# Third stage (output projection, router, experts): the next chunk's preparation moved to earlier expert steps on all four compute engines

A Trainium2 kernel in raw Bass, reviewed for correctness before it was run.

## The reference

~~~python
import numpy as np
import jax
import jax.numpy as jnp
def _softmax(x, axis=-1):
    return jax.nn.softmax(x, axis=axis)
def _gelu(x):
    return jax.nn.gelu(x, approximate=True)
def _silu(x):
    return jax.nn.silu(x)
def _sigmoid(x):
    return jax.nn.sigmoid(x)
def _layernorm(x, axis=-1, eps=1e-05):
    m = jnp.mean(x, axis=axis, keepdims=True)
    v = jnp.var(x, axis=axis, keepdims=True)
    return (x - m) / jnp.sqrt(v + eps)
def _scatter_add(tgt, idx, src, axis=0):
    return tgt.at[idx].add(src)
def _segment_sum(src, seg, n):
    return jax.ops.segment_sum(src, seg, n)
kernel_name = 'mk_sandwich_d1_jaxref_r8_531cce'
def setup_inputs(seed: int=0):
    np.random.seed(seed)
    _w = jnp.asarray
    def _L0_attn_setup():
        import jax, jax.numpy as jnp
        import numpy as np
        import math
        B, S, E = (2, 256, 128)
        H, DC, DR = (16, 32, 128)
        HD = E // H
        def _linear_params(key, din, dout):
            k1, k2 = jax.random.split(key)
            bound = 1.0 / math.sqrt(din)
            w = jax.random.uniform(k1, (din, dout), minval=-bound, maxval=bound, dtype=jnp.float32)
            b = jax.random.uniform(k2, (dout,), minval=-bound, maxval=bound, dtype=jnp.float32)
            return (w, b)
        def _gelu(x):
            return jax.nn.gelu(x, approximate=False)
        def _rope_cos_sin(seq_len, d_rope):
            inv_freq = 1.0 / 10000.0 ** (jnp.arange(0, d_rope, 2, dtype=jnp.float32) / d_rope)
            t = jnp.arange(seq_len, dtype=jnp.float32)
            freqs = t[:, None] * inv_freq[None, :]
            emb = jnp.concatenate([freqs, freqs], axis=-1)
            return (jnp.cos(emb), jnp.sin(emb))
        def _apply_rope(x, cos, sin):
            d = x.shape[-1]
            x1, x2 = (x[..., :d // 2], x[..., d // 2:])
            rot = jnp.concatenate([-x2, x1], axis=-1)
            return x * cos + rot * sin
        key = jax.random.key(seed)
        ks = jax.random.split(key, 10)
        x = jax.random.normal(ks[0], (B, S, E), dtype=jnp.float32)
        wq, bq = _linear_params(ks[1], E, DC)
        wqc, bqc = _linear_params(ks[2], DC, E - DR)
        wqr, bqr = _linear_params(ks[3], E, DR)
        wkv, bkv = _linear_params(ks[4], E, DC)
        wkr, bkr = _linear_params(ks[5], E, DR)
        wkc, bkc = _linear_params(ks[6], DC, E - DR)
        wv, bv = _linear_params(ks[7], DC, E)
        wo, bo = _linear_params(ks[8], E, E)
        return dict(x=x, wq=wq, bq=bq, wqc=wqc, bqc=bqc, wqr=wqr, bqr=bqr, wkv=wkv, bkv=bkv, wkr=wkr, bkr=bkr, wkc=wkc, bkc=bkc, wv=wv, bv=bv, wo=wo, bo=bo)
    _L0_attn_in = _L0_attn_setup()
    def _L0_ffn_setup():
        import jax, jax.numpy as jnp
        import numpy as np
        EPS = 1e-05
        LN_EPS = 1e-05
        NUM_EXPERTS = 8
        TOP_K = 2
        HIDDEN = 128
        INTER = 256
        def _swiglu(x, wg, wu, wd):
            return jax.nn.silu(x @ wg) * (x @ wu) @ wd
        key = jax.random.key(seed)
        ks = jax.random.split(key, 10)
        B, S, H, I, E = (8, 512, HIDDEN, INTER, NUM_EXPERTS)
        std_h = 1.0 / np.sqrt(H)
        std_i = 1.0 / np.sqrt(I)
        return {'x': jax.random.normal(ks[0], (B, S, H), dtype=jnp.float32), 'ln_scale': jnp.ones((H,), dtype=jnp.float32), 'ln_bias': jnp.zeros((H,), dtype=jnp.float32), 'gate_w': jax.random.normal(ks[1], (E, H), dtype=jnp.float32) * 0.01, 'Wg': jax.random.normal(ks[2], (E, H, I), dtype=jnp.float32) * std_h, 'Wu': jax.random.normal(ks[3], (E, H, I), dtype=jnp.float32) * std_h, 'Wd': jax.random.normal(ks[4], (E, I, H), dtype=jnp.float32) * std_i, 'sWg': jax.random.normal(ks[5], (H, I), dtype=jnp.float32) * std_h, 'sWu': jax.random.normal(ks[6], (H, I), dtype=jnp.float32) * std_h, 'sWd': jax.random.normal(ks[7], (I, H), dtype=jnp.float32) * std_i}
    _L0_ffn_in = _L0_ffn_setup()
    _d = {'L0_attn_x': _L0_attn_in['x'], 'L0_attn_wq': _L0_attn_in['wq'], 'L0_attn_bq': _L0_attn_in['bq'], 'L0_attn_wqc': _L0_attn_in['wqc'], 'L0_attn_bqc': _L0_attn_in['bqc'], 'L0_attn_wqr': _L0_attn_in['wqr'], 'L0_attn_bqr': _L0_attn_in['bqr'], 'L0_attn_wkv': _L0_attn_in['wkv'], 'L0_attn_bkv': _L0_attn_in['bkv'], 'L0_attn_wkr': _L0_attn_in['wkr'], 'L0_attn_bkr': _L0_attn_in['bkr'], 'L0_attn_wkc': _L0_attn_in['wkc'], 'L0_attn_bkc': _L0_attn_in['bkc'], 'L0_attn_wv': _L0_attn_in['wv'], 'L0_attn_bv': _L0_attn_in['bv'], 'L0_attn_wo': _L0_attn_in['wo'], 'L0_attn_bo': _L0_attn_in['bo'], 'L0_ffn_ln_scale': _L0_ffn_in['ln_scale'], 'L0_ffn_ln_bias': _L0_ffn_in['ln_bias'], 'L0_ffn_gate_w': _L0_ffn_in['gate_w'], 'L0_ffn_Wg': _L0_ffn_in['Wg'], 'L0_ffn_Wu': _L0_ffn_in['Wu'], 'L0_ffn_Wd': _L0_ffn_in['Wd'], 'L0_ffn_sWg': _L0_ffn_in['sWg'], 'L0_ffn_sWu': _L0_ffn_in['sWu'], 'L0_ffn_sWd': _L0_ffn_in['sWd']}
    _x0 = _d['L0_attn_x']
    _d['L0_attn_x'] = jax.random.normal(jax.random.fold_in(jax.random.key(seed), 1), (4, 1024, 128), dtype=_x0.dtype)
    del _x0
    return _d
def reference(L0_attn_x, L0_attn_wq, L0_attn_bq, L0_attn_wqc, L0_attn_bqc, L0_attn_wqr, L0_attn_bqr, L0_attn_wkv, L0_attn_bkv, L0_attn_wkr, L0_attn_bkr, L0_attn_wkc, L0_attn_bkc, L0_attn_wv, L0_attn_bv, L0_attn_wo, L0_attn_bo, L0_ffn_ln_scale, L0_ffn_ln_bias, L0_ffn_gate_w, L0_ffn_Wg, L0_ffn_Wu, L0_ffn_Wd, L0_ffn_sWg, L0_ffn_sWu, L0_ffn_sWd):
    def _L0_attn_ref(x, wq, bq, wqc, bqc, wqr, bqr, wkv, bkv, wkr, bkr, wkc, bkc, wv, bv, wo, bo):
        import jax, jax.numpy as jnp
        import numpy as np
        import math
        B, S, E = (2, 256, 128)
        H, DC, DR = (16, 32, 128)
        HD = E // H
        def _linear_params(key, din, dout):
            k1, k2 = jax.random.split(key)
            bound = 1.0 / math.sqrt(din)
            w = jax.random.uniform(k1, (din, dout), minval=-bound, maxval=bound, dtype=jnp.float32)
            b = jax.random.uniform(k2, (dout,), minval=-bound, maxval=bound, dtype=jnp.float32)
            return (w, b)
        def _gelu(x):
            return jax.nn.gelu(x, approximate=False)
        def _rope_cos_sin(seq_len, d_rope):
            inv_freq = 1.0 / 10000.0 ** (jnp.arange(0, d_rope, 2, dtype=jnp.float32) / d_rope)
            t = jnp.arange(seq_len, dtype=jnp.float32)
            freqs = t[:, None] * inv_freq[None, :]
            emb = jnp.concatenate([freqs, freqs], axis=-1)
            return (jnp.cos(emb), jnp.sin(emb))
        def _apply_rope(x, cos, sin):
            d = x.shape[-1]
            x1, x2 = (x[..., :d // 2], x[..., d // 2:])
            rot = jnp.concatenate([-x2, x1], axis=-1)
            return x * cos + rot * sin
        b, s, _ = x.shape
        cq = _gelu(x @ wq + bq)
        q_c = cq @ wqc + bqc
        q_r = x @ wqr + bqr
        ckv = _gelu(x @ wkv + bkv)
        k_r = x @ wkr + bkr
        k_c = ckv @ wkc + bkc
        v = (ckv @ wv + bv).reshape(b, s, H, HD).transpose(0, 2, 1, 3)
        cos, sin = _rope_cos_sin(s, DR)
        q_r = _apply_rope(q_r, cos, sin)
        k_r = _apply_rope(k_r, cos, sin)
        q = _gelu(jnp.concatenate([q_c, q_r], axis=-1)).reshape(b, s, H, HD).transpose(0, 2, 1, 3)
        k = _gelu(jnp.concatenate([k_c, k_r], axis=-1)).reshape(b, s, H, HD).transpose(0, 2, 1, 3)
        scale = 1.0 / math.sqrt(HD)
        scores = jnp.einsum('bhqd,bhkd->bhqk', q, k) * scale
        causal = jnp.triu(jnp.ones((s, s), dtype=bool), k=1)
        scores = jnp.where(causal[None, None], -jnp.inf, scores)
        attn = jax.nn.softmax(scores, axis=-1)
        out = jnp.einsum('bhqk,bhkd->bhqd', attn, v)
        out = out.transpose(0, 2, 1, 3).reshape(b, s, E)
        return out @ wo + bo
    def _L0_ffn_ref(x, ln_scale, ln_bias, gate_w, Wg, Wu, Wd, sWg, sWu, sWd):
        import jax, jax.numpy as jnp
        import numpy as np
        EPS = 1e-05
        LN_EPS = 1e-05
        NUM_EXPERTS = 8
        TOP_K = 2
        HIDDEN = 128
        INTER = 256
        def _swiglu(x, wg, wu, wd):
            return jax.nn.silu(x @ wg) * (x @ wu) @ wd
        B, S, H = x.shape
        xf = x.reshape(-1, H)
        mu = jnp.mean(xf, axis=-1, keepdims=True)
        var = jnp.var(xf, axis=-1, keepdims=True)
        xn = (xf - mu) * jax.lax.rsqrt(var + LN_EPS) * ln_scale + ln_bias
        logits = xn @ gate_w.T
        probs = jax.nn.softmax(logits, axis=-1)
        tk_probs, tk_idx = jax.lax.top_k(probs, TOP_K)
        tk_probs = tk_probs / (jnp.sum(tk_probs, axis=-1, keepdims=True) + EPS)
        onehot = tk_idx[..., None] == jnp.arange(NUM_EXPERTS)[None, None, :]
        w = jnp.sum(tk_probs[..., None] * onehot.astype(tk_probs.dtype), axis=1)
        out = _swiglu(xf, sWg, sWu, sWd)
        for e in range(NUM_EXPERTS):
            out = out + w[:, e:e + 1] * _swiglu(xf, Wg[e], Wu[e], Wd[e])
        return out.reshape(B, S, H)
    x = L0_attn_x
    x = x + _layernorm(_L0_attn_ref(_layernorm(x, axis=-1), L0_attn_wq, L0_attn_bq, L0_attn_wqc, L0_attn_bqc, L0_attn_wqr, L0_attn_bqr, L0_attn_wkv, L0_attn_bkv, L0_attn_wkr, L0_attn_bkr, L0_attn_wkc, L0_attn_bkc, L0_attn_wv, L0_attn_bv, L0_attn_wo, L0_attn_bo), axis=-1)
    x = x + _layernorm(_L0_ffn_ref(_layernorm(x, axis=-1), L0_ffn_ln_scale, L0_ffn_ln_bias, L0_ffn_gate_w, L0_ffn_Wg, L0_ffn_Wu, L0_ffn_Wd, L0_ffn_sWg, L0_ffn_sWu, L0_ffn_sWd), axis=-1)
    return x
_drawn_inputs = setup_inputs
def setup_inputs(seed=0):
    import zlib
    import numpy as np
    out = dict(_drawn_inputs(seed))
    spreads = {'L0_ffn_ln_scale': (1.0, 0.2), 'L0_ffn_ln_bias': (0.0, 0.1)}
    factors = {'L0_attn_bqr': 14.865, 'L0_attn_bkr': 19.197}
    for name, (base, spread) in spreads.items():
        noise = np.random.default_rng([zlib.crc32(name.encode()), seed]).standard_normal(out[name].shape)
        drawn = base * np.exp(spread * noise) if base else spread * noise
        out[name] = jnp.asarray(drawn.astype(out[name].dtype))
    for name, factor in factors.items():
        out[name] = (out[name] * factor).astype(out[name].dtype)
    return out
~~~

## The kernel before

This version passed the check below.

Parts that the change does not touch are left out, as marked.

~~~python
from contextlib import ExitStack
import numpy as np
import concourse.bass as bass
from concourse import mybir
F32 = mybir.dt.float32
F32R = mybir.dt.float32r
BF16 = mybir.dt.bfloat16
ALU = mybir.AluOpType
ACT = mybir.ActivationFunctionType
AX_X = mybir.AxisListType.X
P = 128
B, S, E = 4, 1024, 128
H, HD = 16, 8
DC = 32
NE, INTER = 8, 256
EPS = 1e-5
SCALE = HD ** -0.5
NEG = -3.0e38
CT = 512
NT = CT // P
CHUNKS = B * S // CT
PAIRS = CHUNKS // 2
GH = 4
NG = H // GH
G = B * NG
QT = S // P
VW = HD + 1
ROWS = 9 * HD
MROWS = ROWS + 3
KROWS = 96
PAIR_OF_ONES = float(np.array([0x3F803F80], np.uint32).view(np.float32)[0])
DMA = 16
def exists(i, n):
    return not isinstance(i, int) or 0 <= i < n
def wait(eng, sem, value):
# ... lines 36 to 51 left out
STEPS = [
# ... lines 53 to 63 left out
NS = len(STEPS)
HALF0 = 3
PTN = 4
LAG = 2
DIAGS = [[col for kt, q0, n, col in segs if q0 == kt * P] for _, segs in STEPS]
DIAG_UNTIL = [sum(len(d) for d in DIAGS[:s + 1]) for s in range(NS)]
NDIAG = DIAG_UNTIL[-1]
HEAD_ITEMS = [[(7, 0)], [(6, 0)], [(5, 0)], [(4, 0)], [(3, 0), (0, CT)], [(2, 0), (1, CT)]]
MAX_ITEMS = [(hh, tiles) for hh in range(GH) for tiles in HEAD_ITEMS]
NM = len(MAX_ITEMS)
EARLY = 8
# ... lines 75 to 91 left out
N_FIRST = NM + 2 + EARLY
N_ITEMS = NM + 2 + 2
# ... lines 94 to 102 left out
def block_kernel(nc, x_d, wq_d, wqs_d, bq_d, wk_d, wks_d, bk_d, wkv_d, bkv_d, wv_d, bv_d, wo_d, bo_d,
                 zero_d, lns_d, lnb_d, gate_d, wg_d, wu_d, wd_d, swg_d, swu_d, swd_d, cos_d, sin_d, rev_d, out_d):
    qd = nc.dram_tensor("q_parts", (B, E, 3, S), BF16, kind="Internal").ap()
    kd = nc.dram_tensor("k_parts", (B, 3, E, 3, S), BF16, kind="Internal").ap()
    vd = nc.dram_tensor("v_ones", (B, P, QT, H * VW), F32, kind="Internal").ap()
    ad = nc.dram_tensor("attn", (B, NG, 2, P, NT, GH * HD), F32, kind="Internal").ap()
    wd = nc.dram_tensor("route", (2, NT * NE, P), F32, kind="Internal").ap()
    x_v = x_d.rearrange("b (h t p) e -> b h p t e", h=2, p=P)
    out_v = out_d.rearrange("b (h t p) e -> b h p t e", h=2, p=P)
    with ExitStack() as top:
        ps = top.enter_context(nc.psum_tensor("ps", [P, 8, CT], F32))
        psw = ps[:, :, :].rearrange("p b n -> p (b n)")
        def sb(stack, name, shape, dt=F32):
            return stack.enter_context(nc.sbuf_tensor(name, shape, dt))
        def sem(stack, name):
            return stack.enter_context(nc.semaphore(name))
# ... lines 119 to 130 left out
        RING = NG
# ... lines 132 to 136 left out
        IN_DMAS = 8
# ... lines 138 to 144 left out
        LATE = 11
# ... lines 146 to 171 left out
        with ExitStack() as one:
# ... lines 173 to 214 left out
            NSTORE = 7
            W_DMAS = 15
            B_XT, B_C, B_V = 0, 5, 6
            block = one.enter_context(nc.Block())
            @block.sync
            def _(sp):
# ... lines 221 to 237 left out
                def pair(j):
                    for p in range(2):
                        if exists(j + 1, PAIRS):
                            load(j + 1, p)
                        if exists(2 * j + p - 1, CHUNKS):
                            store(j - 1 + p, 1 - p)
                peeled(sp, PAIRS, pair)
# ... lines 245 to 252 left out
            def _(pool):
# ... lines 254 to 264 left out
                nc.gpsimd.affine_select(out=mask[:, S - P:], in_=mask[:, S - P:], compare_op=ALU.is_ge, fill=NEG, base=0,
                                        pattern=[[-1, P]], channel_multiplier=1).then_inc(mask_ok, 1)
                def root(c, p):
                    pool.wait_ge(ln, 3 * c + 3)
                    wait(pool, xn_ok, c - 1)
# ... lines 270 to 275 left out
                def part_low(c, p, i):
                    pool.wait_ge(mid_ok, 2 * c + i + 1)
                    nc.gpsimd.tensor_tensor(parts[:, p, i, 2], rest[:, p, i], parts[:, p, i, 1],
                                            ALU.subtract).then_inc(low_ok, 1)
                root(0, 0)
                root(1, 1)
                pool.wait_ge(rstd_ok, 2)
                fill_qr(0)
                pool.wait_ge(qr_zeros, 1)
                def pair(j):
                    for p in range(2):
                        c = 2 * j + p
                        if exists(c - 1, CHUNKS):
                            part_rest(c - 1, 1 - p, 1)
                            part_low(c - 1, 1 - p, 0)
                            part_low(c - 1, 1 - p, 1)
                        if exists(c + 2, CHUNKS):
                            root(c + 2, p)
                        part_rest(c, p, 0)
                peeled(pool, PAIRS, pair)
# ... lines 296 to 302 left out
            def _(act):
# ... lines 304 to 327 left out
                def pair(j):
                    for p in range(2):
# ... lines 330 to 332 left out
                        act.activation(ckvT[0:DC, p], ps[0:DC, B_C], ACT.Gelu, bias=b_kv[:]).then_inc(ckv_ok, 1)
                        if exists(c - 1, CHUNKS):
                            part_mid(c - 1, 1 - p, 0)
                            part_mid(c - 1, 1 - p, 1)
                        if exists(c + 1, CHUNKS):
                            keep_xT(c + 1, 1 - p)
                        wait(act, stored[p], DMA * NSTORE * j)
# ... lines 340 to 353 left out
            def _(dve):
# ... lines 355 to 370 left out
                def pair(j):
                    for p in range(2):
                        c = 2 * j + p
                        if exists(c + 1, CHUNKS):
                            normalize(c + 1, 1 - p)
                        at = slice(p * CT, (p + 1) * CT)
                        wait(dve, gelu_ok, 4 * c - 4)
                        for i in range(4):
# ... lines 379 to 384 left out
                            if i % 2:
                                dve.wait_ge(rope, 4 * c + i + 1)
                                nc.vector.tensor_tensor(direct[:, p, i // 2], direct[:, p, i // 2],
                                                        turned[:, i // 2], ALU.add).then_inc(added, 1)
                        if exists(c + 2, CHUNKS):
                            stats(j + 1, p)
                peeled(dve, PAIRS, pair)
                fill_kr(1)
            @block.tensor
            def _(pe):
# ... lines 395 to 404 left out
                def pair(j):
                    for p in range(2):
# ... lines 407 to 410 left out
                        for i, w in enumerate((w_q, w_qs, w_k, w_ks)):
                            wait(pe, rope, 4 * (c - 1) + 1 + i)
                            nc.tensor.matmul(ps[:, 1 + i], w[:], xnT[:, p], start=True, stop=True).then_inc(proj, 1)
                        if exists(c + 1, CHUNKS):
                            turn(c + 1, 1 - p)
                        pe.wait_ge(ckv_ok, c + 1)
# ... lines 417 to 422 left out
        with ExitStack() as two:
# ... lines 424 to 446 left out
            B_S, B_O = 4, 6
            NEG_DMAS = 2
# ... lines 449 to 462 left out
            def _(sp):
# ... lines 464 to 477 left out
                def body(g, b, r, slots):
                    if exists(g + 2, G):
                        load(*shifted(b, r, 2))
                    for item in [i for slot in slots for i in slot]:
# ... lines 482 to 494 left out
            def _(pool):
# ... lines 496 to 513 left out
                def body(g, b, r, slots):
                    for s in range(NS):
                        if DIAGS[s]:
                            wait_apart(pool, exp_ok, GH * NS * g + GH * (s + 1), passed_pool)
                        for col in DIAGS[s]:
                            tile = expT[:, (NS * r + s) % PTN, :, col:col + P]
                            nc.gpsimd.affine_select(out=tile, in_=tile, compare_op=ALU.is_ge, fill=0.0, base=0,
                                                    pattern=[[0, GH], [1, P]], channel_multiplier=-1).then_inc(masked, 1)
                        if s in (HALF0, HALF0 + 3) and exists(g + 1, G):
                            f = int(s > HALF0)
                            split_neg(g + 1, (r + 1) % 2, f, used_after(g, "max", 1, NM // 2 * (f + 1) - 1))
                batches(pool, body)
            @block.scalar
            def _(act):
                def keep_out(g, half):
                    act.wait_ge(pv_done, NS * g + (HALF0, NS)[half])
                    if exists(g - 1, G):
                        act.wait_ge(wide_used, used_after(g, "out", -1, 1) if half else used_after(g - 1, "out", 0, 0))
                    act.activation(oT[:, half], ps[:, B_O + half], ACT.Copy).then_inc(oT_ok, 1)
                def body(g, b, r, slots):
                    for s in range(NS):
                        width = sum(n for _, _, n, _ in STEPS[s][1])
                        wait(act, pv_done, NS * g + s - PTN + 1)
                        for hh in range(GH):
                            n = GH * NS * g + GH * s + hh
                            act.wait_ge(score_ready, n + 1)
                            act.activation(expT[:, (NS * r + s) % PTN, hh, 0:width], ps[:, B_S + hh % 2, 0:width],
                                           ACT.Exp, scale=SCALE).then_inc(exp_ok, 1)
                        if s == LAG and exists(g - 1, G):
                            keep_out(g - 1, 1)
                        if s == HALF0 + LAG:
# ... lines 545 to 551 left out
            def _(dve):
# ... lines 553 to 557 left out
                def item(n, odd, kind, g, bb, rr, which):
# ... lines 559 to 571 left out
                    elif kind == "neg":
                        if exists(g - 1, G):
                            pb, pr = shifted(bb, rr, -1)
                            dve.wait_ge(neg_in[pr][which], NEG_DMAS * DMA * (pb + 1))
# ... lines 576 to 595 left out
            def _(pe):
# ... lines 597 to 620 left out
                def product(g, r, s, part):
# ... lines 622 to 632 left out
                    for i, (kt, q0, n, col) in list(enumerate(pieces))[slice(0, cut) if part == 0 else slice(cut, None)]:
                        at = q0 - CT * half
                        for hh in range(GH):
                            last = nc.tensor.matmul(
                                ps[32 * hh:32 * hh + VW, B_O + half, at:at + n], vr[:, r, kt, hh * VW:(hh + 1) * VW],
                                expT[:, (NS * r + s) % PTN, hh, col:col + n], start=first and i == 0,
                                stop=end and i == len(pieces) - 1)
                    if part == (len(pieces) > 1):
                        last.then_inc(pv_done, 1)
                def product_behind(g, r, s, part):
                    if s >= LAG:
                        product(g, r, s - LAG, part)
                    elif exists(g - 1, G):
                        product(g - 1, (r - 1) % NG, s - LAG + NS, part)
                for k, i in enumerate(wide_items(-1)[0]):
                    item(k, k % 2, *item_of(-1, NG - 1, i))
                pe.wait_ge(zeroed, 1)
                def body(g, b, r, slots):
                    k = 0
                    for s in range(NS):
                        for hh in range(GH):
                            n = GH * NS * g + GH * s + hh
                            if s == 0 and hh % 2 == 0:
                                pe.wait_ge(neg_in[r][hh // 2], NEG_DMAS * DMA * (b + 1))
                            wait(pe, exp_ok, n - 1)
# ... lines 658 to 674 left out
        with ExitStack() as three:
# ... lines 676 to 711 left out
            padded = sem(three, "padded")
            pre = sem(three, "pre")
            pre_rstd = sem(three, "pre_rstd")
            pre_pe = sem(three, "pre_pe")
            pre_act = sem(three, "pre_act")
            post = sem(three, "post")
            post_rstd = sem(three, "post_rstd")
            xf_lo_ok = sem(three, "xf_lo_ok")
            y_ready = sem(three, "y_ready")
# ... lines 721 to 727 left out
            CHUNK_DMAS = NG + 1
            NX = NE + 1
            NH = 2 * NX
            (Y_PRE, LN_Y, X_MID, LN_X, LN_F, LG_MAX, LG_SUB, PICK) = (1, 5, 6, 10, 14, 15, 16, 36)
            K_PRE = PICK
            B_ACC, B_A, B_B, B_C = 4, 5, 6, 7
# ... lines 734 to 742 left out
            def _(sp):
                def load(j, p):
                    c = 2 * j + p
                    wait(sp, pre, K_PRE * (c - 2) + X_MID)
                    wait(sp, pre_pe, 6 * (c - 2) + 1)
                    for hg in range(NG):
                        sp.dma_start(at3[:, p, :, hg * GH * HD:(hg + 1) * GH * HD],
                                     at_row(ad, j)[hg, p]).then_inc(chunk_in[p], DMA)
                    sp.dma_start(x3[:, p], at_row(x_v, j)[p]).then_inc(chunk_in[p], DMA)
                def spread_w(j, p):
                    c = 2 * j + p
                    sp.wait_ge(pre_act, 5 * c + 5)
                    sp.dma_start(wd[p], wT[:]).then_inc(w_out, DMA)
                    wait_apart(sp, w_out, DMA * (c + 1), passed_sp)
                    wait(sp, hw_ok, 2 * NE * (c - 1))
                    for e in range(NE):
                        sp.dma_start(w_all[:, p, e, :].rearrange("q (t n) -> q t n", n=P),
                                     wd[p].rearrange("(t e) n -> e t n", e=NE)[e].partition_broadcast(P)
                                     ).then_inc(w_in3[p], DMA)
                def store(j, p):
                    c = 2 * j + p
                    sp.wait_ge(post, 5 * c + 5)
                    sp.dma_start(at_row(out_v, j)[p], yo[:, p]).then_inc(y_out[p], DMA)
                def before():
                    load(0, 0)
                    load(0, 1)
                    spread_w(0, 0)
                def body(c, j, p):
                    if exists(c - 1, CHUNKS):
                        store(j - 1 + p, 1 - p)
                    if exists(c + 1, CHUNKS):
                        spread_w(j + p, 1 - p)
                    if exists(c + 2, CHUNKS):
                        load(j + 1, p)
                def after():
                    store(PAIRS - 1, 1)
                    for p in range(2):
                        sp.wait_ge(y_out[p], DMA * PAIRS)
                steps3(sp, before, body, after)
            @block.gpsimd
            def _(pool):
                def root(ready, count, k, done):
                    pool.wait_ge(ready, count)
                    nc.gpsimd.tensor_tensor(rstd[:, k], ve[:, k], neghalf[:], ALU.pow).then_inc(done, 1)
                def weigh(c, j, p, s):
                    for i in range(2):
                        n = NH * c + 2 * s + i
                        pool.wait_ge(h_ok, n + 1)
                        if i == 0:
                            pool.wait_ge(w_in3[p], DMA * (NE * j + NE))
                        nc.gpsimd.tensor_tensor(hu[:, (2 * s + i + 2 * p) % 4], hu[:, (2 * s + i + 2 * p) % 4],
                                                w_all[:, p, s - 1], ALU.mult).then_inc(hw_ok, 1)
                def before():
                    for k in range(3):
                        root(pre, (4, 9, 13)[k], k, pre_rstd)
                def body(c, j, p):
                    for s in range(NX):
                        if s > 0:
                            weigh(c, j, p, s)
                        if s == 1:
                            if exists(c - 1, CHUNKS):
                                root(post, 5 * (c - 1) + 3, 3, post_rstd)
                            if exists(c + 1, CHUNKS):
                                root(pre, K_PRE * (c + 1) + 4, 0, pre_rstd)
                        if s == 2 and exists(c + 1, CHUNKS):
                            root(pre, K_PRE * (c + 1) + 9, 1, pre_rstd)
                        if s == 3 and exists(c + 1, CHUNKS):
                            root(pre, K_PRE * (c + 1) + 13, 2, pre_rstd)
                def after():
                    root(post, 5 * (CHUNKS - 1) + 3, 3, post_rstd)
                steps3(pool, before, body, after)
            @block.scalar
            def _(act):
                def pre_a(c):
                    act.wait_ge(pre_pe, 6 * c + 1)
                    act.activation(atT[:], ps[:, B_A], ACT.Copy).then_inc(pre_act, 1)
                def pre_b(c, p):
                    act.wait_ge(pre_pe, 6 * c + 3)
                    act.activation(xf_hi[:, p], ps[:, B_A], ACT.Copy).then_inc(pre_act, 1)
                    act.wait_ge(pre_pe, 6 * c + 4)
                    act.activation(xrT[:], ps[:, B_B], ACT.Identity, scale=cols[:, 4:5],
                                   bias=cols[:, 5:6]).then_inc(pre_act, 1)
                def pre_c(c):
                    act.wait_ge(pre, K_PRE * c + LG_SUB)
                    act.activation(ex[:], lg[:], ACT.Exp).then_inc(pre_act, 1)
                def pre_d(c):
                    act.wait_ge(pre_pe, 6 * c + 6)
                    wait(act, w_out, DMA * c)
                    act.activation(wT[:], ps[0:NT * NE, B_A, 0:P], ACT.Copy).then_inc(pre_act, 1)
                def keep_acc(c):
                    act.wait_ge(down, NH * (c + 1))
                    act.activation(accT[:], ps[:, B_ACC], ACT.Copy).then_inc(acc_ok, 1)
                def before():
                    act.wait_ge(late_in, DMA * LATE)
                    pre_a(0)
                    pre_b(0, 0)
                    pre_c(0)
                    pre_d(0)
                def body(c, j, p):
                    for s in range(NX):
                        for i in range(2):
                            n = NH * c + 2 * s + i
                            act.wait_ge(gate_ready, n + 1)
                            wait(act, h_ok, n - 1)
                            act.activation(gs[:, i], ps[:, 2 * i], ACT.Silu).then_inc(silu_ok, 1)
                        if s == 0 and exists(c - 1, CHUNKS):
                            keep_acc(c - 1)
                        if exists(c + 1, CHUNKS):
                            if s == 0:
                                pre_a(c + 1)
                            if s == 4:
                                pre_b(c + 1, 1 - p)
                            if s == 5:
                                pre_c(c + 1)
                            if s == 8:
                                pre_d(c + 1)
                steps3(act, before, body, lambda: keep_acc(CHUNKS - 1))
            @block.vector
            def _(dve):
                v = nc.vector
                def normalize(out, src, k):
                    for t in range(NT):
                        last = v.tensor_scalar(out[:, t], src[:, t], mv[:, k, t, 0:1], rstd[:, k, t:t + 1],
                                               ALU.subtract, ALU.mult)
                    return last
                def pre_a(c):
                    dve.wait_ge(pre_pe, 6 * c + 2)
                    base = K_PRE * c
                    v.tensor_tensor(proj_out[:], ps[:, B_B].rearrange("p (t e) -> p t e", e=E),
                                    bo_all[:].unsqueeze(1).to_broadcast([P, NT, E]), ALU.add).then_inc(pre, 1)
                    dve.wait_ge(pre, base + Y_PRE)
                    ln_stats(dve, pre, base + Y_PRE, proj_out[:], st[:, 0], mv[:, 0], ve[:, 0])
                def pre_b(c, j, p):
                    base = K_PRE * c
                    dve.wait_ge(pre_rstd, 3 * c + 1)
                    normalize(normed, proj_out, 0).then_inc(pre, 1)
                    dve.wait_ge(pre, base + LN_Y)
                    dve.wait_ge(chunk_in[p], DMA * CHUNK_DMAS * (j + 1))
                    v.tensor_tensor(x_mid[:, p], x3[:, p], normed[:], ALU.add).then_inc(pre, 1)
                    dve.wait_ge(pre, base + X_MID)
                    ln_stats(dve, pre, base + X_MID, x_mid[:, p], st[:, 1], mv[:, 1], ve[:, 1])
                def pre_c(c, p):
                    base = K_PRE * c
                    dve.wait_ge(pre_rstd, 3 * c + 2)
                    normalize(xf, x_mid[:, p], 1).then_inc(pre, 1)
                    dve.wait_ge(pre, base + LN_X)
                    ln_stats(dve, pre, base + LN_X, xf[:], st[:, 2], mv[:, 2], ve[:, 2])
                    dve.wait_ge(pre_rstd, 3 * c + 3)
                    normalize(xr, xf, 2).then_inc(pre, 1)
                def pre_lo(c, p):
                    dve.wait_ge(pre_act, 5 * c + 2)
                    v.tensor_tensor(xf_lo[:, p], ps[:, B_A], xf_hi[:, p], ALU.subtract).then_inc(xf_lo_ok, 1)
                def over(k):
                    return sc[:, k].unsqueeze(2).to_broadcast([P, NT, NE])
                def pre_d(c):
                    base = K_PRE * c
                    dve.wait_ge(pre_pe, 6 * c + 5)
                    logits = ps[:, B_C, 0:NT * NE].rearrange("p (t e) -> p t e", e=NE)
                    v.reduce_max(sc[:, 0], logits, AX_X).then_inc(pre, 1)
                    dve.wait_ge(pre, base + LG_MAX)
                    v.tensor_tensor(lg[:], logits, over(0), ALU.subtract).then_inc(pre, 1)
                def pre_e(c):
                    dve.wait_ge(pre_act, 5 * c + 4)
                    rank = rev[:].rearrange("p (t e) -> p t e", e=NE)
                    at = K_PRE * c + LG_SUB
                    ops = [
                        lambda: v.reduce_sum(sc[:, 1], ex[:], AX_X),
                        lambda: v.reciprocal(sc[:, 2], sc[:, 1]),
                        lambda: v.tensor_tensor(pr[:], ex[:], over(2), ALU.mult),
                        lambda: v.reduce_max(sc[:, 3], pr[:], AX_X),
                        lambda: v.tensor_tensor(eq[:, 0], pr[:], over(3), ALU.is_equal),
                        lambda: v.tensor_tensor(ri[:, 0], eq[:, 0], rank, ALU.mult),
                        lambda: v.reduce_max(sc[:, 4], ri[:, 0], AX_X),
                        lambda: v.tensor_tensor(oh[:, 0], ri[:, 0], over(4), ALU.is_equal),
                        lambda: v.scalar_tensor_tensor(pm[:], oh[:, 0], -2.0, pr[:], ALU.mult, ALU.add),
                        lambda: v.reduce_max(sc[:, 5], pm[:], AX_X),
                        lambda: v.tensor_tensor(eq[:, 1], pm[:], over(5), ALU.is_equal),
                        lambda: v.tensor_tensor(ri[:, 1], eq[:, 1], rank, ALU.mult),
                        lambda: v.reduce_max(sc[:, 6], ri[:, 1], AX_X),
                        lambda: v.tensor_tensor(oh[:, 1], ri[:, 1], over(6), ALU.is_equal),
                        lambda: v.tensor_tensor(oh[:, 2], oh[:, 0], oh[:, 1], ALU.add),
                        lambda: v.tensor_tensor(pw[:], pr[:], oh[:, 2], ALU.mult),
                        lambda: v.tensor_tensor(sc[:, 7], sc[:, 3], sc[:, 5], ALU.add),
                        lambda: v.tensor_scalar_add(sc[:, 7], sc[:, 7], EPS),
                        lambda: v.reciprocal(sc[:, 8], sc[:, 7]),
                        lambda: v.tensor_tensor(w_pad[:, 0:NT * NE].rearrange("p (t e) -> p t e", e=NE), pw[:], over(8),
                                                ALU.mult),
                    ]
                    assert LG_SUB + len(ops) == K_PRE
                    for k, op in enumerate(ops):
                        if k:
                            dve.wait_ge(pre, at + k)
                        op().then_inc(pre, 1)
                def post_a(c):
                    dve.wait_ge(y_ready, c + 1)
                    ln_stats(dve, post, 5 * c, ps[:, B_C].rearrange("p (t e) -> p t e", e=E), st[:, 3], mv[:, 3], ve[:, 3])
                def post_b(c, j, p):
                    dve.wait_ge(post_rstd, c + 1)
                    normalize(y, ps[:, B_C].rearrange("p (t e) -> p t e", e=E), 3).then_inc(post, 1)
                    dve.wait_ge(post, 5 * c + 4)
                    wait(dve, y_out[p], DMA * j)
                    v.tensor_tensor(yo[:, p], y[:], x_mid[:, p], ALU.add).then_inc(post, 1)
                def before():
                    v.memset(w_pad[:], 0.0).then_inc(padded, 1)
                    dve.wait_ge(padded, 1)
                    dve.wait_ge(late_in, DMA * LATE)
                    pre_a(0)
                    pre_b(0, 0, 0)
                    pre_c(0, 0)
                    pre_lo(0, 0)
                    pre_d(0)
                    pre_e(0)
                def body(c, j, p):
                    for s in range(NX):
                        for i in range(2):
                            n = NH * c + 2 * s + i
                            dve.wait_ge(up_ready, n + 1)
                            dve.wait_ge(silu_ok, n + 1)
                            wait(dve, down, n - 3)
                            v.tensor_tensor(hu[:, (2 * s + i + 2 * p) % 4], gs[:, i], ps[:, 2 * i + 1],
                                            ALU.mult).then_inc(h_ok, 1)
                        if exists(c - 1, CHUNKS):
                            if s == 1:
                                post_a(c - 1)
                            if s == 2:
                                post_b(c - 1, j - 1 + p, 1 - p)
                        if exists(c + 1, CHUNKS):
                            if s == 1:
                                pre_a(c + 1)
                            if s == 2:
                                pre_b(c + 1, j + p, 1 - p)
                            if s == 3:
                                pre_c(c + 1, 1 - p)
                            if s == 5:
                                pre_lo(c + 1, 1 - p)
                                pre_d(c + 1)
                            if s == 6:
                                pre_e(c + 1)
                def after():
                    post_a(CHUNKS - 1)
                    post_b(CHUNKS - 1, PAIRS - 1, 1)
                steps3(dve, before, body, after)
            @block.tensor
            def _(pe):
                def turn(bank, src, ready, count, out, tiles=NT):
                    pe.wait_ge(ready, count)
                    for t in range(tiles):
                        last = nc.tensor.transpose(ps[:, bank, t * P:(t + 1) * P], src[:, t * P:(t + 1) * P], identf[:])
                    last.then_inc(out, 1)
                def flat(a):
                    return a.rearrange("p t e -> p (t e)")
                def pre_a(c, j, p):
                    wait(pe, pre_act, 5 * c)
                    turn(B_A, flat(at3[:, p]), chunk_in[p], DMA * CHUNK_DMAS * (j + 1), pre_pe)
                def pre_b(c):
                    pe.wait_ge(pre_act, 5 * c + 1)
                    for t in range(NT):
                        last = nc.tensor.matmul(ps[:, B_B, t * P:(t + 1) * P], atT[:, t * P:(t + 1) * P], wo[:],
                                                start=True, stop=True)
                    last.then_inc(pre_pe, 1)
                def pre_c(c):
                    turn(B_A, flat(xf[:]), pre, K_PRE * c + LN_X, pre_pe)
                    turn(B_B, flat(xr[:]), pre, K_PRE * c + LN_F, pre_pe)
                def pre_d(c):
                    pe.wait_ge(pre_act, 5 * c + 3)
                    for t in range(NT):
                        last = nc.tensor.matmul(ps[:, B_C, t * NE:(t + 1) * NE], xrT[:, t * P:(t + 1) * P], gate[:],
                                                start=True, stop=True)
                    last.then_inc(pre_pe, 1)
                def pre_e(c):
                    pe.wait_ge(xf_lo_ok, c + 1)
                    turn(B_A, w_pad, pre, K_PRE * (c + 1), pre_pe, 1)
                def three_passes(out, which, e, cols_i, p):
                    nc.tensor.matmul(out, w_hi[:, which, e, cols_i], xf_hi[:, p], start=True, stop=False)
                    nc.tensor.matmul(out, w_hi[:, which, e, cols_i], xf_lo[:, p], start=False, stop=False)
                    return nc.tensor.matmul(out, w_lo[:, which, e, cols_i], xf_hi[:, p], start=False, stop=True)
                def down_product(c, p, s):
                    for i in range(2):
                        if s == 0:
                            if i == 0:
                                wait(pe, acc_ok, c)
                            pe.wait_ge(h_ok, NH * c + i + 1)
                        else:
                            pe.wait_ge(hw_ok, 2 * NE * c + 2 * (s - 1) + i + 1)
                        nc.tensor.matmul(ps[:, B_ACC], wdn[:, (s - 1) % NX, i], hu[:, (2 * s + i + 2 * p) % 4],
                                         start=s == 0 and i == 0, stop=s == NX - 1 and i == 1).then_inc(down, 1)
                def turn_y(c):
                    turn(B_C, accT, acc_ok, c + 1, y_ready)
                def before():
                    pe.wait_ge(late_in, DMA * LATE)
                    pre_a(0, 0, 0)
                    pre_b(0)
                    pre_c(0)
                    pre_d(0)
                    pre_e(0)
                def body(c, j, p):
                    for s in range(NX):
                        if s == 0:
                            pe.wait_ge(xf_lo_ok, c + 1)
                        for i in range(2):
                            n = NH * c + 2 * s + i
                            cols_i = slice(i * P, (i + 1) * P)
                            wait(pe, silu_ok, n - 1)
                            three_passes(ps[:, 2 * i], 0, (s - 1) % NX, cols_i, p).then_inc(gate_ready, 1)
                            wait(pe, h_ok, n - 1)
                            three_passes(ps[:, 2 * i + 1], 1, (s - 1) % NX, cols_i, p).then_inc(up_ready, 1)
                        if s > 0:
                            down_product(c, p, s - 1)
                        elif exists(c - 1, CHUNKS):
                            down_product(c - 1, 1 - p, NX - 1)
                        if s == 1 and exists(c - 1, CHUNKS):
                            turn_y(c - 1)
                        if exists(c + 1, CHUNKS):
                            if s == 0:
                                pre_a(c + 1, j + p, 1 - p)
                            if s == 1:
                                pre_b(c + 1)
                            if s == 4:
                                pre_c(c + 1)
                            if s == 5:
                                pre_d(c + 1)
                            if s == 8:
                                pre_e(c + 1)
                def after():
                    down_product(CHUNKS - 1, 1, NX - 1)
                    turn_y(CHUNKS - 1)
                steps3(pe, before, body, after)
def rotary_tables():
    inv = (np.float32(1.0) / np.float32(10000.0) ** (np.arange(0, E, 2, dtype=np.float32) / np.float32(E)))
    freqs = np.arange(S, dtype=np.float32)[:, None] * inv.astype(np.float32)[None, :]
    emb = np.concatenate([freqs, freqs], axis=-1)
    return np.cos(emb), np.sin(emb)
def kernel(**inputs):
    import concourse.bacc as bacc
    from concourse.bass_utils import run_bass_kernel_spmd
    a = {k: np.asarray(v) for k, v in inputs.items()}
    turned = (np.arange(E) + E // 2) % E
    cos, sin = rotary_tables()
    sign = np.where(np.arange(E) < E // 2, -1.0, 1.0).astype(np.float32)
    rev = np.tile(np.arange(NE, 0, -1, dtype=np.float32), NT)
    wq, bq, wk, bk = (a["L0_attn_" + n] for n in ("wqr", "bqr", "wkr", "bkr"))
    arrays = dict(
        x=a["L0_attn_x"], wq=wq, wqs=wq[:, turned], bq=np.stack([bq, bq[turned]], 1),
        wk=wk, wks=wk[:, turned], bk=np.stack([bk, bk[turned]], 1),
        wkv=a["L0_attn_wkv"], bkv=a["L0_attn_bkv"][:, None], wv=a["L0_attn_wv"], bv=a["L0_attn_bv"][None, :],
        wo=a["L0_attn_wo"], bo=a["L0_attn_bo"],
        zero=np.zeros((MROWS - ROWS, GH * S // 2), np.float32), lns=a["L0_ffn_ln_scale"][:, None], lnb=a["L0_ffn_ln_bias"][:, None],
        gate=a["L0_ffn_gate_w"].T, wg=a["L0_ffn_Wg"], wu=a["L0_ffn_Wu"], wd=a["L0_ffn_Wd"],
        swg=a["L0_ffn_sWg"], swu=a["L0_ffn_sWu"], swd=a["L0_ffn_sWd"],
        cos=cos.T, sin=(sin * sign).T, rev=rev,
    )
    nc = bacc.Bacc("TRN2", target_bir_lowering=False, num_devices=1)
    arrays = {f"in_{n}": np.ascontiguousarray(v) for n, v in arrays.items()}
    args = [nc.dram_tensor(n, v.shape, mybir.dt.from_np(v.dtype), kind="ExternalInput").ap() for n, v in arrays.items()]
    out = nc.dram_tensor("out", (B, S, E), F32, kind="ExternalOutput").ap()
    block_kernel(nc, *args, out)
    r = run_bass_kernel_spmd(nc, [arrays], core_ids=[0])
    return r.results[0]["out"]
~~~

## The change

While the experts of chunk c run, each engine also prepares chunk c+1: attention transpose, output projection, three layer norms, router logits and routing weights. The change starts this chain earlier, with the transpose ahead of the first gate product. It splits the last normalize into `pre_r`, so that most stages finish one or two expert steps sooner. The routing weights are then ready at step 6 instead of step 8, which leaves time to spread them by DMA before the next chunk needs them.

~~~diff
--- before.py
+++ after.py
@@ -798,17 +798,12 @@
                 def body(c, j, p):
                     for s in range(NX):
                         if s > 0:
                             weigh(c, j, p, s)
-                        if s == 1:
-                            if exists(c - 1, CHUNKS):
-                                root(post, 5 * (c - 1) + 3, 3, post_rstd)
-                            if exists(c + 1, CHUNKS):
-                                root(pre, K_PRE * (c + 1) + 4, 0, pre_rstd)
-                        if s == 2 and exists(c + 1, CHUNKS):
-                            root(pre, K_PRE * (c + 1) + 9, 1, pre_rstd)
-                        if s == 3 and exists(c + 1, CHUNKS):
-                            root(pre, K_PRE * (c + 1) + 13, 2, pre_rstd)
+                        if s == 1 and exists(c - 1, CHUNKS):
+                            root(post, 5 * (c - 1) + 3, 3, post_rstd)
+                        if s < 3 and exists(c + 1, CHUNKS):
+                            root(pre, K_PRE * (c + 1) + (4, 9, 13)[s], s, pre_rstd)
                 def after():
                     root(post, 5 * (CHUNKS - 1) + 3, 3, post_rstd)
                 steps3(pool, before, body, after)
             @block.scalar
@@ -839,23 +834,23 @@
                     pre_c(0)
                     pre_d(0)
                 def body(c, j, p):
                     for s in range(NX):
+                        if s == 0 and exists(c + 1, CHUNKS):
+                            pre_a(c + 1)
                         for i in range(2):
                             n = NH * c + 2 * s + i
                             act.wait_ge(gate_ready, n + 1)
                             wait(act, h_ok, n - 1)
                             act.activation(gs[:, i], ps[:, 2 * i], ACT.Silu).then_inc(silu_ok, 1)
                         if s == 0 and exists(c - 1, CHUNKS):
                             keep_acc(c - 1)
                         if exists(c + 1, CHUNKS):
-                            if s == 0:
-                                pre_a(c + 1)
+                            if s == 3:
+                                pre_b(c + 1, 1 - p)
                             if s == 4:
-                                pre_b(c + 1, 1 - p)
-                            if s == 5:
                                 pre_c(c + 1)
-                            if s == 8:
+                            if s == 6:
                                 pre_d(c + 1)
                 steps3(act, before, body, lambda: keep_acc(CHUNKS - 1))
             @block.vector
             def _(dve):
@@ -886,8 +881,9 @@
                     dve.wait_ge(pre_rstd, 3 * c + 2)
                     normalize(xf, x_mid[:, p], 1).then_inc(pre, 1)
                     dve.wait_ge(pre, base + LN_X)
                     ln_stats(dve, pre, base + LN_X, xf[:], st[:, 2], mv[:, 2], ve[:, 2])
+                def pre_r(c):
                     dve.wait_ge(pre_rstd, 3 * c + 3)
                     normalize(xr, xf, 2).then_inc(pre, 1)
                 def pre_lo(c, p):
                     dve.wait_ge(pre_act, 5 * c + 2)
@@ -948,8 +944,9 @@
                     dve.wait_ge(late_in, DMA * LATE)
                     pre_a(0)
                     pre_b(0, 0, 0)
                     pre_c(0, 0)
+                    pre_r(0)
                     pre_lo(0, 0)
                     pre_d(0)
                     pre_e(0)
                 def body(c, j, p):
@@ -966,18 +963,20 @@
                                 post_a(c - 1)
                             if s == 2:
                                 post_b(c - 1, j - 1 + p, 1 - p)
                         if exists(c + 1, CHUNKS):
+                            if s == 0:
+                                pre_a(c + 1)
                             if s == 1:
-                                pre_a(c + 1)
+                                pre_b(c + 1, j + p, 1 - p)
                             if s == 2:
-                                pre_b(c + 1, j + p, 1 - p)
+                                pre_c(c + 1, 1 - p)
                             if s == 3:
-                                pre_c(c + 1, 1 - p)
-                            if s == 5:
+                                pre_r(c + 1)
+                            if s == 4:
                                 pre_lo(c + 1, 1 - p)
                                 pre_d(c + 1)
-                            if s == 6:
+                            if s == 5:
                                 pre_e(c + 1)
                 def after():
                     post_a(CHUNKS - 1)
                     post_b(CHUNKS - 1, PAIRS - 1, 1)
@@ -1036,8 +1035,10 @@
                     pre_d(0)
                     pre_e(0)
                 def body(c, j, p):
                     for s in range(NX):
+                        if s == 0 and exists(c + 1, CHUNKS):
+                            pre_a(c + 1, j + p, 1 - p)
                         if s == 0:
                             pe.wait_ge(xf_lo_ok, c + 1)
                         for i in range(2):
                             n = NH * c + 2 * s + i
@@ -1053,16 +1054,14 @@
                         if s == 1 and exists(c - 1, CHUNKS):
                             turn_y(c - 1)
                         if exists(c + 1, CHUNKS):
                             if s == 0:
-                                pre_a(c + 1, j + p, 1 - p)
-                            if s == 1:
                                 pre_b(c + 1)
+                            if s == 3:
+                                pre_c(c + 1)
                             if s == 4:
-                                pre_c(c + 1)
-                            if s == 5:
                                 pre_d(c + 1)
-                            if s == 8:
+                            if s == 6:
                                 pre_e(c + 1)
                 def after():
                     down_product(CHUNKS - 1, 1, NX - 1)
                     turn_y(CHUNKS - 1)
~~~

## The check

The check is the build for the chip, then a run in the instruction-level simulator with its race detector on. The run must end, and the outputs must be finite and agree with the reference within bounds. The ways it can end:

A. it passes
B. a data race: two accesses to the same memory (SBUF, PSUM or DRAM) that nothing orders, a PSUM bank conflict among them
C. a semaphore race: a wait that different increments can meet, or an increment or clear that is not ordered with a wait and can change what the wait sees
D. deadlock or hang: instructions wait on each other for ever, whether the build finds the cycle, the simulator stops, or the run times out
E. NaN or inf turns up in an output or on the way
F. wrong values: finite, but they differ from the reference by more than the check allows
G. a read of memory that was never written or still holds another tile's data, or an access out of bounds
H. the build refuses the kernel: no space, an operand or instruction that the hardware rules do not allow, or a check of the builder such as low-precision accumulation
I. the chip stops the program with an error

## The review, before the run

**PSUM banks.**
- B_A: `pre_a(c+1)` now precedes the gate products. It still has `wait(pe, pre_act, 5 * c)` with c+1, so the `wT` copy of chunk c has left the bank. `pre_e(c)` had already waited for `xf_lo_ok`. Safe.
- B_B: the projection at step 0 waits for `pre_act` 5(c+1)+1, which follows the `xrT` copy of chunk c. The `xr` transpose waits for LN_F, which comes after Vector has read the projection. Safe.
- B_C: `turn_y(c-1)` is ordered after the logits of chunk c through `pre_e(c)`. The logits of c+1 at step 4 follow LN_F from `pre_r` at step 3. That comes after `post_b(c-1)` at step 2 and its wait on `post`. Safe.

**Counts.** `pre` still receives 36 increments per chunk, in the same order: 1, 4, 5, 6, 9, 10, 13, 14, 15, 16, 36. `pre_pe` stays at 6, `pre_act` at 5 and `pre_rstd` at 3. `(4, 9, 13)[s]` with slot `s` matches the old roots.

**Deadlock.**
- Step 0: PE `pre_a` → ACT `pre_a` → PE `pre_b` → DVE `pre_a` → Pool root 0. PE's last `down_product(c-1)` needs only Pool's previous trip.
- Step 1: Pool weighs, then takes the post root (DVE `post_a`), then root 1 (DVE `pre_b`). DVE runs them in that order too.
- Steps 2 and 3: root 2 follows `weigh(c, 2)`. `pre_r`, PE `pre_c` and ACT `pre_b` follow in step 3. DVE's hidden product there needs `down` ≥ 18c+4, which PE reaches in step 2.
- Steps 4 to 6: logits, exp, routing and `wT` each wait only for an earlier or equal step.
- SP loads c+2 after spreading c+1, and neither depends on body(c+1).

**Single buffers.** `atT`, `xrT`, `xf`, `xr`, `lg`, `ex` and `w_pad` are each rewritten only after their writer has waited on a later count of the reader. `wT` is guarded by `w_out`. `xf_hi` and `xf_lo` of the other parity are written after PE's step 3 transposes, past the reads of chunk c-1. `w_all` keeps its `hw_ok` wait.

**x_mid: the place to trust least.** This buffer has two slots, by chunk parity, so chunks c-1 and c+1 share slot 1-p. Its value lives from `pre_b` until the final residual add in `post_b`:

`v.tensor_tensor(yo[:, p], y[:], x_mid[:, p], ALU.add)`

Before the change, step 2 of body(c) ran `post_b(c - 1, j - 1 + p, 1 - p)` and then `pre_b(c + 1, j + p, 1 - p)`. The read came just before the overwrite in Vector's program order. Between them stands `dve.wait_ge(pre, base + LN_Y)` in `pre_b`, on the normalize that Vector issues after that read.

Now `pre_b(c+1)` is at step 1, while `post_b(c-1)` stays at step 2. In body(1), step 1 executes

`v.tensor_tensor(x_mid[:, p], x3[:, p], normed[:], ALU.add)`

for chunk 2 into slot 0. Step 2 then forms chunk 0's output as y(0) + x_mid(2). The normalized expert output is right, but the residual belongs to other tokens.

This happens whenever c-1 and c+1 both exist, which is c = 1..6. Output chunks 0 to 5 of 8 are wrong. Chunks 6 and 7 are right, because body(7) has no next chunk and `after` handles the last.

The residual is the input plus a normalized row, so its entries are of order one, and so is the error. No tolerance covers that.

The race detector has nothing to report here. Both accesses are on Vector, and `dve.wait_ge(pre, base + X_MID)` completes the write before the later read. All values are finite and written. The run ends, and the comparison fails.

The remedy is to run `post_b(c-1)` before `pre_b(c+1)`, or to give `x_mid` a third slot.

Chances: A 3%, B 3%, C 1%, D 3%, E 0.5%, F 88%, G 0.5%, H 0.5%, I 0.5%.

Forecast: F.

## The result

The version gave wrong values.

~~~text
output 0 (4, 1024, 128): relative error 7.059e-01 (under 2e-2 is asked for); farthest at (0, 529, 103): -2.985365390777588 for 3.603921890258789
~~~

## The repair

A later version passed the same check. Against the failing version:

~~~diff
--- before.py
+++ after.py
@@ -786,27 +786,27 @@
                     nc.gpsimd.tensor_tensor(rstd[:, k], ve[:, k], neghalf[:], ALU.pow).then_inc(done, 1)
                 def weigh(c, j, p, s):
                     for i in range(2):
                         n = NH * c + 2 * s + i
                         pool.wait_ge(h_ok, n + 1)
                         if i == 0:
                             pool.wait_ge(w_in3[p], DMA * (NE * j + NE))
                         nc.gpsimd.tensor_tensor(hu[:, (2 * s + i + 2 * p) % 4], hu[:, (2 * s + i + 2 * p) % 4],
                                                 w_all[:, p, s - 1], ALU.mult).then_inc(hw_ok, 1)
+                        if s == 1 and i == 0 and exists(c - 1, CHUNKS):
+                            root(post, 5 * (c - 1) + 3, 3, post_rstd)
                 def before():
                     for k in range(3):
                         root(pre, (4, 9, 13)[k], k, pre_rstd)
                 def body(c, j, p):
                     for s in range(NX):
                         if s > 0:
                             weigh(c, j, p, s)
-                        if s == 1 and exists(c - 1, CHUNKS):
-                            root(post, 5 * (c - 1) + 3, 3, post_rstd)
                         if s < 3 and exists(c + 1, CHUNKS):
                             root(pre, K_PRE * (c + 1) + (4, 9, 13)[s], s, pre_rstd)
                 def after():
                     root(post, 5 * (CHUNKS - 1) + 3, 3, post_rstd)
                 steps3(pool, before, body, after)
             @block.scalar
             def _(act):
                 def pre_a(c):
                     act.wait_ge(pre_pe, 6 * c + 1)
@@ -952,22 +952,22 @@
                 def body(c, j, p):
                     for s in range(NX):
                         for i in range(2):
                             n = NH * c + 2 * s + i
                             dve.wait_ge(up_ready, n + 1)
                             dve.wait_ge(silu_ok, n + 1)
                             wait(dve, down, n - 3)
                             v.tensor_tensor(hu[:, (2 * s + i + 2 * p) % 4], gs[:, i], ps[:, 2 * i + 1],
                                             ALU.mult).then_inc(h_ok, 1)
+                            if s == 1 and i == 0 and exists(c - 1, CHUNKS):
+                                post_a(c - 1)
                         if exists(c - 1, CHUNKS):
                             if s == 1:
-                                post_a(c - 1)
-                            if s == 2:
                                 post_b(c - 1, j - 1 + p, 1 - p)
                         if exists(c + 1, CHUNKS):
                             if s == 0:
                                 pre_a(c + 1)
                             if s == 1:
                                 pre_b(c + 1, j + p, 1 - p)
                             if s == 2:
                                 pre_c(c + 1, 1 - p)
                             if s == 3:
@@ -1041,24 +1041,24 @@
                         if s == 0:
                             pe.wait_ge(xf_lo_ok, c + 1)
                         for i in range(2):
                             n = NH * c + 2 * s + i
                             cols_i = slice(i * P, (i + 1) * P)
                             wait(pe, silu_ok, n - 1)
                             three_passes(ps[:, 2 * i], 0, (s - 1) % NX, cols_i, p).then_inc(gate_ready, 1)
                             wait(pe, h_ok, n - 1)
                             three_passes(ps[:, 2 * i + 1], 1, (s - 1) % NX, cols_i, p).then_inc(up_ready, 1)
+                            if s == 1 and i == 0 and exists(c - 1, CHUNKS):
+                                turn_y(c - 1)
                         if s > 0:
                             down_product(c, p, s - 1)
                         elif exists(c - 1, CHUNKS):
                             down_product(c - 1, 1 - p, NX - 1)
-                        if s == 1 and exists(c - 1, CHUNKS):
-                            turn_y(c - 1)
                         if exists(c + 1, CHUNKS):
                             if s == 0:
                                 pre_b(c + 1)
                             if s == 3:
                                 pre_c(c + 1)
                             if s == 4:
                                 pre_d(c + 1)
                             if s == 6:
                                 pre_e(c + 1)
~~~

## Which parts matter

Each of these was run through the same check:

- only the part of the repair at lines 795 to 795 (from `def before():`) of the failing version: failed with a data race ("RaceCondition: Single-core race (core 0) / WRITE(rstd3) without proper synchronization with prior op WRITE(rstd3) which is Pool instruction #368, but this WRITE is only synchronized with Pool instructions through #365. / Prior Instruction I-9662 :  PL TensorTensor wait:S[post]>=3 out=[dt.float32@rstd3_set+12:[[16, 128], [1, 4]]] in=[dt.float32@ve3_set+12:[[16, 128], [1, 4]], dt.float32@neghalf_set:[[4, 128], [1, 4]]] op=AluOpType.pow  update:S[post_rstd]++1")
- only the part of the repair at lines 802 to 803 (from `if s == 1 and exists(c - 1, CHUNKS):`) of the failing version: deadlocked ("DeadlockException: Deadlock detected! / simulate(): machine quiescent with 55 timeline(s) still parked — deadlock: /   core 0 I-10090: parked on SemWait { wait: SyncWait { sync_type: semaphore, id: 167, ant_name: Some("pre_pe"), wait_mode: sem_ge_imm, wait_value: Some(15), wait_reg: None }, receive_overhead_ns: 8 }")
- only the part of the repair at lines 961 to 964 (from `if exists(c - 1, CHUNKS):`) of the failing version: passed the check
- only the part of the repair at lines 1050 to 1050 (from `if s > 0:`) of the failing version: failed with a data race ("PsumBankConflict: PSUM bank conflict (core 0): DVE READ(ps) and the earlier PE WRITE(ps) both use PSUM bank 7, partitions 0-31, and nothing orders them: the earlier instruction is PE instruction #3290 and engine DVE is only synchronized with PE instructions through #3284. Two engines may not access one 2048-byte PSUM bank within the same 32-partition quadrant at the same time, reads included and whether or not their bytes overlap (here partitions 0-127 on PE and 0-127 on DVE): the bank is one single-ported RAM per partition and the hardware does not arbi")
- only the part of the repair at lines 1054 to 1055 (from `if s == 1 and exists(c - 1, CHUNKS):`) of the failing version: deadlocked ("DeadlockException: Deadlock detected! / simulate(): machine quiescent with 55 timeline(s) still parked — deadlock: /   core 0 I-10105: parked on SemWait { wait: SyncWait { sync_type: semaphore, id: 177, ant_name: Some("h_ok"), wait_mode: sem_ge_imm, wait_value: Some(23), wait_reg: None }, receive_overhead_ns: 8 }")

## Why

**The fault.** `x_mid` has two slots, chosen by chunk parity, so chunks c-1 and c+1 share slot 1-p. A chunk's value is written in `pre_b` and last read in `post_b`, by `v.tensor_tensor(yo[:, p], y[:], x_mid[:, p], ALU.add)`.

In the version that passed, step 2 of `body(c)` ran `post_b(c - 1, j - 1 + p, 1 - p)` and then `pre_b(c + 1, j + p, 1 - p)`. The read came first in Vector program order. The change moved `pre_b` to `if s == 1:` and left `post_b` at `if s == 2:`.

In `body(1)`, step 1 now overwrites slot 0 with chunk 2. Step 2 then computes chunk 0's output as y(0) + x_mid(2). This recurs for c = 1 to 6, so each of chunks 0 to 5 takes the residual of the chunk two after it.

**The message.** The farthest element is batch 0, row 529, which is in the second half of that batch. If `at_row` (left out) picks batch j, that is chunk 1, one of the six. The formula behind 7.059e-01 is not shown and only one element is printed. The number is therefore not derived here, and no run lists the wrong chunks.

**What cures it.** The runs of parts decide: the Vector part alone, at lines 961 to 964, passed. It puts `post_b` at step 1, ahead of `pre_b(c + 1, ...)` in the same step, so the old residual is read before the slot is rewritten. This restores the order and is a cure.

The part also moves `post_a` between the two hidden products of step 1. The code shows no need of that for the values. Changing only `if s == 2:` to `if s == 1:` above `post_b` should be enough, because `root(post, ...)` on Pool follows `weigh(c, j, p, 1)`, whose products Vector has already made. That smaller edit is not run.

**What is unrelated.** The Pool and PE edits move `root(post, ...)` and `turn_y` earlier within step 1. The passing run did without them. Their single-part failures come from splitting each move in half:

- Line 795 alone adds a second `root(post, ...)`. Two Pool writes to `rstd3` then have nothing ordering them.
- Lines 802 to 803 alone remove the only in-loop post root. Vector stops in `post_b(0)` in step 2 of `body(1)`, which stands before `pre_c(2)`. PE's `pre_c(2)` in step 3 lacks `LN_X`, so `pre_pe` stays at 14. The wait for 15 is 6·2+3, which is ScalarE's `pre_b(2)`.
- Line 1050 alone runs `turn_y` twice. PE writes bank 7, which is `B_C`, with nothing ordering that write and a Vector read of the bank.
- Lines 1054 to 1055 alone leave no in-loop `turn_y`. Vector stops in `post_a(0)`, after the two hidden products of step 1 of `body(1)`, when `h_ok` is 18+4 = 22. The printed wait is for 23. PE and ScalarE each reach that wait in step 3, and the message does not say whose it prints; Pool has the same wait in `weigh` of step 2 but stops before it, at the post root of step 1.

The evidence does not settle whether the Pool and PE edits gain time.

## On a chip

A chip should add the same wrong residuals without an error, because the overwrite and the late read stand in this order in one engine's instruction stream and `dve.wait_ge(pre, base + X_MID)` completes the write first. This rests on the code and on the Trainium skill's page "PSUM — Partial Sum Buffer", which states that VectorE's queue is strict FIFO; no chip run is shown.

## The review in hindsight

The review was right in letter and cause. The deciding step was to treat `x_mid` as a value with a lifetime: written in `pre_b`, last read in `post_b`, in two slots shared by chunks c-1 and c+1. It then compared the step numbers of the two calls before and after the change.

It also gave the reason for F rather than B: both accesses are on Vector, and the wait after the write orders it before the later read. The failing run bears this out, since no race was reported.

Its first remedy, to run `post_b(c-1)` before `pre_b(c+1)`, is what the passing Vector part does. Its second, a third slot for `x_mid`, is not run. The claim that exactly chunks 0 to 5 are wrong follows from the code, and the one printed element agrees with it without proving it. No real flaw in the argument for F shows.

## What to carry to other kernels

When a stage of a software pipeline is moved earlier, take each buffer that the stage writes, find the last read of the value already in that slot, and check that the read still comes first and what orders it before the write, whether the reader is another engine or the same one. The race detector said nothing here, because write and read were properly ordered, only in the wrong order. When a producer moves, the last consumer of the old value must still come before it, or the buffer needs another slot; here the Vector part, which moved `post_a` and `post_b`, was enough to pass.
